# A change to a kernel

A Trainium2 kernel in raw Bass. Each change is traced through the code before it is run; then its result is given, and at the end why.

## The inputs

The reference program's inputs, by name, type and shape:

~~~text
L0_attn_x: float32 [2, 512, 512]
L0_attn_w_q: float32 [512, 512]
L0_attn_w_k: float32 [512, 512]
L0_attn_w_v: float32 [512, 512]
L0_attn_w_o: float32 [512, 512]
L0_ffn_gate_w: float32 [1376, 512]
L0_ffn_up_w: float32 [1376, 512]
L0_ffn_down_w: float32 [512, 1376]
L0_ffn_gate_scale: float32 []
L0_ffn_up_scale: float32 []
L0_ffn_down_scale: float32 []
L1_attn_in_proj_w: float32 [18560, 512]
L1_attn_conv_w: float32 [10240, 1, 4]
L1_attn_conv_b: float32 [10240]
L1_attn_dt_bias: float32 [128]
L1_attn_A_log: float32 [128]
L1_attn_D: float32 [128]
L1_attn_norm_w: float32 [8192]
L1_attn_out_w: float32 [512, 8192]
L1_ffn_lora_A: float32 [8, 16, 512]
L1_ffn_lora_B: float32 [8, 512, 16]
L1_ffn_W: float32 [512, 512]
L1_ffn_bias: float32 [512]
L1_ffn_lora_weights: float32 [8]
~~~

## The kernel

This version passes the check below. Parts that the changes do not touch are left out, as marked.

~~~python
from contextlib import ExitStack
import concourse.bass as bass
import numpy as np
from concourse import mybir
F32 = mybir.dt.float32
F32R = mybir.dt.float32r
ALU = mybir.AluOpType
ACT = mybir.ActivationFunctionType
AX = mybir.AxisListType
P = 128
B, L, D = 2, 512, 512
T = B * L
KT = D // P
NH, DK = 32, 16
HQ = 4
NQUAD = NH // HQ * B
# ... lines 17 to 23 left out
FF = 1376
FT = -(-FF // P)
# ... lines 26 to 30 left out
NTOK = T // CS
NC = L // CS
HU = 8
CU = HU * HP // P
# ... lines 35 to 37 left out
ENTRIES = ["B", "C", "g0", "x0", "x1", "g1", "x2", "x3", "g2", "turn B", "g3", "products",
# ... lines 39 to 55 left out
def after(eng, sem, value):
    if not isinstance(value, int) or value > 0:
        eng.wait_ge(sem, value)
class FeedMarks:
    def __init__(self, nc, ctx, name, raw_slots):
        self.arrived = [ctx.enter_context(nc.semaphore(f"{name}_arrived{s}")) for s in range(raw_slots)]
        self.hi_done = ctx.enter_context(nc.semaphore(f"{name}_hi_done"))
        self.lo_done = ctx.enter_context(nc.semaphore(f"{name}_lo_done"))
class Feed:
    def __init__(self, nc, ctx, name, slots, raw_slots, used, side="left", home=None, marks=None, halves=None):
        self.slots, self.raw_slots, self.used = slots, raw_slots, used
        self.begun = 0
        self.raw = home
        if home is None:
            self.raw = ctx.enter_context(nc.sbuf_tensor(f"{name}_raw", [P, raw_slots, 512], F32, side=side))
        if halves is None:
            halves = [ctx.enter_context(nc.sbuf_tensor(f"{name}_{n}", [P, slots, 512], F32R, side=side))
                      for n in ("hi", "lo")]
        self.hi, self.lo = halves
        marks = FeedMarks(nc, ctx, name, raw_slots) if marks is None else marks
        self.arrived, self.hi_done, self.lo_done = marks.arrived, marks.hi_done, marks.lo_done
# ... lines 77 to 110 left out
def product(pe, out, whi, wlo, xhi, xlo, start, stop):
    pe.matmul(out, wlo, xhi, start=start, stop=False)
# ... lines 113 to 120 stand in the diff
                  "shift_done normed turned hi_done lo_done").split())
        self.x_in = [sem(f"x_in{t}") for t in range(NTOK)]
        sb = lambda n, s: ctx.enter_context(nc.sbuf_tensor(f"ln0_{n}", s, F32))
        self.stats = sb("stats", [P, NTOK, 6])
        self.mv = sb("mean_var", [P, NTOK, 2])
        self.rs = sb("rstd", [P, NTOK])
        self.shift = sb("shift", [P, NTOK])
        self.c, self.x_load, self.x, self.xhi, self.xlo, self.slots = c, x_load, x, xhi, xlo, slots
# ... lines 129 to 142 left out
    def load(self, sp):
        for t in range(NTOK):
            sp.dma_start(self.x[:, t, :], self.x_load[self.tokens(t), :]).then_inc(self.x_in[t], 16)
    def load_vectors(self, sp):
        sp.dma_start(self.c.vec[:], self.c.vec_dram).then_inc(self.vec_in, 16)
# ... lines 148 to 165 left out
    def high(self, act, t):
        act.wait_ge(self.turned, t + 1)
        act.activation(self.xhi[:, :, self.tokens(t)], self.slot(t), ACT.Copy).then_inc(self.hi_done, 1)
    def scalar(self, act, feed):
        for t in range(NTOK + 3):
            if t >= 3:
                self.high(act, t - 3)
            if 1 <= t <= NTOK:
                self.normalise(act, t - 1)
            if t < NTOK:
                self.root(act, t)
            if 3 <= t < 3 + feed.begun:
                feed.split_hi(act, 0, t - 3, 0)
# ... lines 179 to 189 left out
    def low(self, dve, t):
        dve.wait_ge(self.hi_done, t + 1)
        dve.tensor_tensor(self.xlo[:, :, self.tokens(t)], self.slot(t),
                          self.xhi[:, :, self.tokens(t)].bitcast(F32), ALU.subtract).then_inc(self.lo_done, 1)
    def vector(self, dve):
        dve.memset(self.c.eps[:], LN_EPS).then_inc(self.eps_ready, 1)
        for t in range(NTOK + 3):
            if 1 <= t <= NTOK:
                self.scalars(dve, t - 1)
            if t < NTOK:
                self.moments(dve, t)
            if t >= 3:
                self.low(dve, t - 3)
def over_partitions(rows):
    return rows.rearrange("g t -> (g t)").rearrange("(p k) -> p k", p=P)
class Hidden:
    def __init__(self, nc, ctx, h, qs, ks):
        sem = lambda n: ctx.enter_context(nc.semaphore(f"hid_{n}"))
        self.hi_done, self.lo_done = sem("hi_done"), sem("lo_done")
        self.h = h
        part = lambda x: x[:].rearrange("p n j t -> p n (j t)")
        self.hi, self.lo = part(qs), part(ks)
    def high(self, act, k):
        act.activation(self.hi[:, k % 2, :], self.h[:, k, :], ACT.Copy).then_inc(self.hi_done, 1)
    def low(self, dve, k):
        dve.wait_ge(self.hi_done, k + 1)
# ... lines 216 to 223 stand in the diff
        self.stacked = [sem(f"stacked{i}") for i in range(NB)]
        self.qs, self.ks = qs, ks
        self.vs = sb("vs", [P, 2, NC, HQ, 32])
        self.v = sb("v", [P, NTOK, D])
        self.neg_hi, self.neg_lo = sem("neg_hi"), sem("neg_lo")
        self.max_in = [sem(f"max_in{i}") for i in range(NB)]
        self.nmh = sb("nmh", [HQ * 4, 2, P], F32R)
        self.nml = sb("nml", [HQ * 4, 2, P], F32R)
        self.mx = sb("mx", [P, 2, HQ * 4])
        self.nm = sb("nm", [P, 2, HQ * 4])
    def clear(self, pool):
        pool.memset(self.ks[:].bitcast(F32), 1.0).then_inc(self.cleared, 1)
# ... lines 236 to 247 left out
    def row_step(self, pe, rows, it, i, u, deep):
        n = it * NB + i
        if u == 0:
            pe.wait_ge(self.stacked[i], (it + 1) * 12 * 16)
        after(pe, self.max_done, n * 8 + (u - deep + 1))
        qt = u % 4
        for half in range(2):
            at = slice(half * HALF, half * HALF + KSTACK)
            mm = pe.matmul(rows[:, u % deep, half, :], self.qs[at, i, u // 4, qt * P:(qt + 1) * P],
                           self.ks[at, i, u // 4, :], start=True, stop=True)
        mm.then_inc(self.row_sum, 1)
# ... lines 259 to 284 left out
    def neg_max(self, sp, it, i):
        n = it * NB + i
        sp.wait_ge(self.neg_lo, n + 1)
        for r, src in ((0, self.nmh), (1, self.nml)):
            for half in range(2):
                at = half * HALF + KSTACK + r
                sp.dma_start(self.qs[at:at + 1, i, :, :].bitcast(F32)
                             .rearrange("o j (q t) -> o (j q) t", q=4),
                             src[half * 8:half * 8 + 8, i % 2, :].bitcast(F32)).then_inc(self.max_in[i], 16)
    def negate(self, dve, it, i):
        n = it * NB + i
        dve.wait_ge(self.max_done, n * 8 + 8)
# ... lines 297 to 305 stand in the diff
        qk_hi = ctx.enter_context(nc.sbuf_tensor("qk_hi", [P, NR, T], F32R))
# ... lines 307 to 327 stand in the diff
                    sp.dma_start(c.qk_dram[part, n % 2 * KT + n // 2], src[:, n % NR, :].bitcast(F32)
                                 ).then_inc(parts_out[n % NR], 16)
            norm.load(sp)
            feed.begin_load(sp)
            norm.load_vectors(sp)
            for n in range(3 * KT):
                if n >= feed.begun:
                    feed.load(sp, w, W_QKV + n, 0, n)
                if n >= S + 2:
                    parts(n - S - 2)
            for s in parts_out[0:2]:
                sp.wait_ge(s, 32)
            sp.wait_ge(st.cleared, 2)
            for i, n in enumerate(range(3 * KT - S - 2, nqk)):
                st.stack(sp, c, 0, i)
                parts(n)
# ... lines 344 to 354 stand in the diff
                    pe.wait_ge(feed.lo_done, n + 1)
                    if n >= 3:
                        pe.wait_ge(qk_l, n - 2)
                for k in ks:
                    mm = product(pe, ps[:, n % 3, b, :], feed.hi[:, s, k * P:(k + 1) * P],
                                 feed.lo[:, s, k * P:(k + 1) * P], xhi[:, k, b * L:(b + 1) * L],
                                 xlo[:, k, b * L:(b + 1) * L], k == 0, k == KT - 1)
                if b == B - 1:
                    mm.then_inc(tile_done, 1)
            for t in range(NTOK - 2):
                norm.turn(pe, t)
            pe.wait_ge(norm.lo_done, NC)
            half(0, 0, range(KT // 2))
            norm.turn(pe, NTOK - 2)
            half(0, 0, range(KT // 2, KT))
            norm.turn(pe, NTOK - 1)
            half(1, 0)
            pe.wait_ge(norm.lo_done, NTOK)
            half(0, 1)
            half(1, 1)
# ... lines 375 to 386 stand in the diff
                                 k == 0, k == KT - 1)
# ... lines 388 to 399 stand in the diff
                act.activation(qk_hi[:, n % NR, :], ps[:, n % 3, :, :].rearrange("p b t -> p (b t)"),
                               ACT.Copy, scale=scale[n]).then_inc(qk_h, 1)
            norm.scalar(act, feed)
            for n in range(3 * KT):
                if n >= feed.begun:
                    feed.split_hi(act, 0, n, n // feed.raw_slots)
                if n >= S:
                    hi(n - S)
            for t in range(NTOK):
                act.wait_ge(v_sum, t + 1)
                act.activation(v[:, t, :], pv[:, t % 2, :], ACT.Copy).then_inc(v_out, 1)
# ... lines 411 to 418 stand in the diff
                                         scale[n], qk_hi[:, n % NR, :].bitcast(F32),
                                         ALU.mult, ALU.subtract).then_inc(qk_l, 1)
            norm.vector(dve)
            dve.wait_ge(feed.lo_done, feed.begun)
            for n in range(3 * KT):
                if n >= feed.begun:
                    feed.split_lo(dve, 0, n)
                if n >= S:
                    lo(n - S)
            for i in range(2):
                for u in range(8):
                    st.maximum(dve, ps, 0, i, u, 2)
# ... lines 431 to 436 stand in the diff
        for k in (1, 0):
# ... lines 438 to 446 stand in the diff
        half_done, tanh_done, evac_done, scale_set = map(sem, "half_done tanh_done evac_done scale_set".split())
        key_sum, stacked, qs, ks, vs, v = st.key_sum, st.stacked, st.qs, st.ks, st.vs, st.v
        neg_hi, neg_lo, max_in = st.neg_hi, st.neg_lo, st.max_in
        sb = lambda n, s, d=F32: ctx.enter_context(nc.sbuf_tensor(f"att_{n}", s, d))
        pt = sb("pt", [P, 2, HQ, L])
        scales = sb("scales", [P, 3])
        rows = ctx.enter_context(nc.psum_tensor("att_rows", [P, 1, 2, L], F32))
        keys = ctx.enter_context(nc.psum_tensor("att_keys", [P, 2, L], F32))
# ... lines 455 to 461 stand in the diff
            return 2 * (FT - PER * (NIT - 1)) if last else 2 * PER
# ... lines 463 to 469 left out
        def sweep(eng, body):
            body(0, False)
            with eng.Fori(1, NIT - 1) as it:
                body(it, False)
# ... lines 474 to 481 stand in the diff
                src = v[:, i % 2 * NC:(i % 2 + 1) * NC, bass.ds(it * P + i // 2 * 64, 64)]
                pool.tensor_copy(vs[:, i % 2, :, :, 0:DK],
                                 src.rearrange("p t (h d) -> p t h d", h=HQ)).then_inc(v_staged, 1)
            def body(it, last):
                for i in range(NB):
                    stage(it, i)
                    for k in range(8):
# ... lines 489 to 497 stand in the diff
            def weights(it, i, last):
                for k in range(8):
                    for nn, half in ended(i * 8 + k, last):
                        if half == 0:
                            feed.load(sp, w, W_FFN + tile(it, nn + 5), it * (2 * PER), nn + 5)
            def body(it, last):
                for i in range(NB):
                    if not isinstance(it, int) or it > 0 or i > 0:
                        st.neg_max(sp, it, i)
                    if not (last and i >= 1):
                        st.stack(sp, c, *step(it, i, 3))
                    if i > 0:
                        out(it, i - 1)
                        weights(it, i - 1, last)
                    elif not isinstance(it, int) or it > 0:
                        out(it - 1, NB - 1)
                        weights(it - 1, NB - 1, False)
            for n in range(feed.begun, 5):
# ... lines 516 to 523 stand in the diff
                    pe.wait_ge(max_in[i], (it + 1) * 4 * 16)
                after(pe, exp_done, n * 16 + (u - 1))
                kt, j = u // HQ, PAIRED[u % HQ]
                at = slice(j // 2 * HALF, j // 2 * HALF + KSTACK + 2)
                pe.matmul(keys[:, u % 2, :], ks[at, i, j % 2, kt * P:(kt + 1) * P],
                          qs[at, i, j % 2, :], start=True, stop=True).then_inc(key_sum, 1)
            def pv(it, i, kt):
# ... lines 531 to 539 left out
            def gate_up(it, m):
# ... lines 541 to 550 left out
                if k == KT - 1 and p == 2:
                    mm.then_inc(half_done if b == 0 else tile_done, 1)
            def body(it, last):
                for i in range(NB):
                    for k in range(8):
# ... lines 556 to 559 left out
                        if k == 1 and not (last and i == NB - 1):
                            st.turn(pe, c, ptr, *step(it, i, 1))
                        if k == 0 and i > 0:
                            pv(it, i - 1, NC - 1)
                        elif k == 0 and (not isinstance(it, int) or it > 0):
                            pv(it - 1, NB - 1, NC - 1)
                        if k in (2, 4, 6):
# ... lines 567 to 576 stand in the diff
                if i >= 2:
                    dve.wait_ge(out_moved[i % 2], (it * 2 + 1) * 8 * 16)
                elif not isinstance(it, int) or it > 0:
                    dve.wait_ge(out_moved[i % 2], it * 2 * 8 * 16)
                dve.tensor_copy(oe[:, i % 2, :], pvs[:]).then_inc(out_copied, 1)
            def inner(it, nn, b):
                n = tile(it, nn)
                dst = h[:, bass.ds(it * PER + nn // 2, 1), b * L:(b + 1) * L].rearrange("p j t -> p (j t)")
                if nn % 2 == 0:
                    dve.wait_ge(tanh_done, it * (2 * PER) + (nn + b + 1))
                    dve.scalar_tensor_tensor(dst, dst, 1.0, gu[:, b, :], ALU.add, ALU.mult).then_inc(evac_done, 1)
                else:
                    dve.wait_ge(half_done if b == 0 else tile_done, n + 1)
                    dve.wait_ge(evac_done, n * 2 + (b - 1))
                    dve.scalar_tensor_tensor(dst, gu[:, b, :], scales[:, 1:2], dst, ALU.mult, ALU.mult
                                             ).then_inc(evac_done, 1)
            def body(it, last):
                for i in range(NB):
                    for k in range(8):
# ... lines 596 to 602 left out
                        if k == 3 and not (last and i == NB - 1):
                            st.low(dve, ptr, *step(it, i, 1))
                        if k == 7 and not (last and i >= NB - 2):
                            st.negate(dve, *step(it, i, 2))
                        for nn, b in ended(kk - 1, last) if kk else ():
                            inner(it, nn, b)
                        if last and i == NB - 1 and k in (4, 5):
# ... lines 610 to 615 stand in the diff
            dve.wait_ge(scale_set, 2)
            dve.tensor_tensor(scales[:, 1:2], scales[:, 0:1], scales[:, 2:3], ALU.mult).then_inc(scale_set, 1)
# ... lines 618 to 625 stand in the diff
                act.wait_ge(key_sum, n * 16 + (u + 1))
                after(act, pv_step, n * NC + (kt - 1))
                act.activation(pt[:, kt % 2, PAIRED[u % HQ], :], keys[:, u % 2, :], ACT.Exp).then_inc(exp_done, 1)
            def gate(it, nn, b):
                n = tile(it, nn)
                act.wait_ge(half_done if b == 0 else tile_done, n + 1)
                dst = h[:, bass.ds(it * PER + nn // 2, 1), b * L:(b + 1) * L].rearrange("p j t -> p (j t)")
                act.activation(dst, gu[:, b, :], ACT.Tanh, scale=scales[:, 0:1]).then_inc(tanh_done, 1)
            def events(it, kk, last):
                for nn, b in ended(kk, last):
                    if nn % 2 == 0:
# ... lines 637 to 642 stand in the diff
                    for u in range(16):
                        exps(it, i, u)
# ... lines 645 to 647 left out
                        if last and i == NB - 1 and u in (6, 8):
                            act.wait_ge(key_sum, NQUAD * 16 - 2 * 16)
                            hid.high(act, u // 2 - 3)
                        if u == 4 and not (last and i == NB - 1):
# ... lines 652 to 659 stand in the diff
         stats_done, var_done, std_done, rstd_done, scaled, turned, hi_done, lo_done, x_turned, x_copied) = map(
            sem, ("recip normed a_hi_done a_lo_done o_hi_done x_in summed added "
                  "stats_done var_done std_done rstd_done scaled turned hi_done lo_done x_turned x_copied").split())
        att_in = [sem(f"att_in{k}") for k in range(2)]
        x_out = [sem(f"x_out{k}") for k in range(2)]
        sb = lambda n, s, d=F32: ctx.enter_context(nc.sbuf_tensor(f"down_{n}", s, d))
        h_hi, h_lo = hid.hi, hid.lo
# ... lines 667 to 677 left out
        ps = ctx.enter_context(nc.psum_tensor("down_ps", [P, NTOK, D], F32))
        FIRST = 2 * FT
        OUT = FIRST + FT
# ... lines 681 to 701 stand in the diff
                    ssm_feed.begin_load(sp)
            sp.wait_ge(a_lo_done, KT)
            sp.wait_ge(h_lo_done, 4)
            sp.dma_start(x1, c.x_rows.rearrange("(n p) d -> p n d", p=P)).then_inc(x_in, 16)
            for t in range(NTOK):
                sp.wait_ge(x_copied, t + 1)
                sp.dma_start(c.x1_dram[:, :, tokens(t)], xt[:, t % 2, :, :]).then_inc(x_out[t % 2], 16)
        def tensor(pe, dt_tile, first_tile):
            for k in range(FT):
                n = FIRST + k
                pe.wait_ge(feed.lo_done, n + 1)
# ... lines 713 to 718 stand in the diff
            def turn_norm(t):
                pe.wait_ge(scaled, t + 1)
# ... lines 721 to 748 left out
        def scalar(act):
            def h_high(k):
                act.wait_ge(tile_done, FIRST + k - 1)
# ... lines 752 to 772 left out
            def high(t):
                act.wait_ge(turned, t + 1)
                act.activation(xhi[:, :, tokens(t)], turned_tile(t), ACT.Copy).then_inc(hi_done, 1)
# ... lines 776 to 788 left out
        def vector(dve):
# ... lines 790 to 813 left out
            def add(t):
# ... lines 815 to 817 left out
                dve.tensor_tensor(x1[:, t, :], x1[:, t, :], ps[:, t, :], ALU.add).then_inc(added, 1)
# ... lines 819 to 840 left out
        def gpsimd(pool):
            for n in range(FIRST + 2, OUT):
                feed.split_lo(pool, 0, n)
            for k in range(KT):
                n = OUT + k
                pool.wait_ge(o_hi_done, k + 1)
                pool.tensor_tensor(o_lo[:, k, :], feed.raw[:, n % feed.raw_slots, :], o_hi[:, k, :].bitcast(F32),
                                   ALU.subtract).then_inc(feed.lo_done, 1)
            dt_feed.begin_lo(pool)
            ssm_feed.begin_lo(pool)
        self.sync, self.tensor, self.scalar, self.vector, self.gpsimd = sync, tensor, scalar, vector, gpsimd
        self.first_tokens = lambda pe: pe.wait_ge(lo_done, NTOK // B)
        self.all_tokens = lambda pe: pe.wait_ge(lo_done, NTOK)
        self.bank_free = lambda pe, bank: pe.wait_ge(x_copied, bank + 1)
        def sums_written(eng):
# ... lines 856 to 862 stand in the diff
         seg_done, exp_done, cecl_done, st_done, y_done, states_done, decayed,
         state_done, t2_done, g_done, sq_done, sqa_done, sqs_done, cb_sum, cb_done,
         bt_turned, bt_done, c_copied, var_sum, var_done, var_out) = map(
            sem, (
# ... lines 867 to 870 left out
        dt_act, dt_dve, dt_turned, dt_copied, cum_out, par_out = map(
            sem, "dt_act dt_dve dt_turned dt_copied cum_out par_out".split())
        pre_done = sem("pre_done")
        rms_in, rms_sum, rms_std, rms_inv, rms_out = map(sem, "rms_in rms_sum rms_std rms_inv rms_out".split())
        cum_in = [sem(f"cum_in{i}") for i in range(2)]
# ... lines 876 to 881 stand in the diff
        gt = sb("gt", [P, 2, CU, T])
# ... lines 883 to 921 left out
        FIRST = ENTRIES.index("x4")
# ... lines 923 to 1010 left out
        o.tiles_done = lambda eng: eng.wait_ge(tile_done, after_tiles)
        o.unit0_gated = lambda eng: eng.wait_ge(g_done, G * NS - NTOK)
        o.unit0_summed = lambda eng: eng.wait_ge(t2_done, G * NS - NTOK)
        o.unit1_gated = lambda eng: eng.wait_ge(g_done, G * NS)
        o.unit1_summed = lambda eng, early=0: eng.wait_ge(t2_done, G * NS - early)
        o.scores_read = lambda eng: eng.wait_ge(y_done, G * NS)
        o.weights_split = lambda eng: eng.wait_ge(feed.lo_done, G * GT + NPRE + 1)
        o.base_copied = lambda eng: eng.wait_ge(pre_done, KT)
        o.squares_copied = lambda eng: eng.wait_ge(var_done, 2 * G)
        o.turn_read = lambda eng: eng.wait_ge(xp_done, G * NS)
        o.rstd_written = lambda eng: eng.wait_ge(rms_out, 16)
        o.squares_written = lambda eng: eng.wait_ge(var_out, 2 * G * B * 16)
        def groups_written(eng, groups):
            for q in g_out:
                eng.wait_ge(q, groups * (NS // 2) * 16)
        o.groups_written = groups_written
        out = Output(nc, ctx, c, w, marks, o, x_out)
        block = ctx.enter_context(nc.Block())
# ... lines 1029 to 1032 left out
        def _(sp):
# ... lines 1034 to 1037 left out
            def sums(g, s):
                arrays = 2 if s % NC > 0 else 1
                after(sp, seg_done, g * NS + (s - 1))
                after(sp, cecl_done, g * NCA + (carry(s - 1) if s > 0 else -1))
                src = c.cum_dram[s % NTOK, 0:arrays, bass.ds(g * (2 * HU) + s // NTOK * HU, HU), :]
                sp.dma_start(cumb[:, s % 2, 0:arrays, :, :], src.partition_broadcast(P)).then_inc(cum_in[s % 2], 16)
# ... lines 1044 to 1055 left out
            def squares_out(g, unit):
                sp.wait_ge(var_done, g * 2 + (unit + 1))
# ... lines 1058 to 1063 stand in the diff
                    weight((0, e))
                if e == 8:
                    down.sums_written(sp)
# ... lines 1067 to 1084 left out
            def body(g, last):
                for s in range(NS):
# ... lines 1087 to 1101 left out
                    if last and s == 8:
                        sp.wait_ge(var_out, 2 * (G - 1) * B * 16)
# ... lines 1104 to 1121 left out
        def _(pe):
# ... lines 1123 to 1135 left out
            def entry(g, e, batches=range(B)):
# ... lines 1137 to 1139 left out
                if is_tile(e):
# ... lines 1141 to 1148 left out
                    if batches[-1] == B - 1:
                        mm.then_inc(tile_done, 1)
# ... lines 1151 to 1213 left out
            def dt_product(pe, b):
                down.bank_free(pe, B + b)
                if b == 0:
                    pe.wait_ge(dt_feed.lo_done, 1)
                    down.first_tokens(pe)
                for k in range(KT):
                    mm = product(pe, pp[:, 1, b, :], dt_feed.hi[:, 0, k * P:(k + 1) * P],
                                 dt_feed.lo[:, 0, k * P:(k + 1) * P], xhi[:, k, b * L:(b + 1) * L],
                                 xlo[:, k, b * L:(b + 1) * L], k == 0, k == KT - 1)
                if b == B - 1:
                    mm.then_inc(dt_tile, 1)
# ... lines 1225 to 1230 stand in the diff
            first_tile(pe, 1)
            for e in range(1, FIRST):
# ... lines 1233 to 1269 left out
        def _(act):
# ... lines 1271 to 1273 left out
            def first_tap(g, e):
                g, e = place(g, e)
                act.wait_ge(tile_done, g * GT + (rank(e, is_tile) + 1))
# ... lines 1277 to 1284 left out
            def copy_pre(i):
                act.wait_ge(tile_done, G * GT + (i + 1))
# ... lines 1287 to 1294 left out
            def silu(g, e):
# ... lines 1296 to 1300 left out
                else:
                    act.wait_ge(tile_done, g * GT + (rank(e, is_tile) + 1))
# ... lines 1303 to 1330 left out
            def copy_squares(k, unit):
                act.wait_ge(var_sum, k + 1)
                act.activation(sqs[0:32 * B, unit, 0:L], p_state[0:32 * B, :], ACT.Copy).then_inc(var_done, 1)
            def lora_high():
                act.wait_ge(dt_dve, 6 + NTOK)
                act.wait_ge(tile_done, G * GT + LORA + 1)
# ... lines 1337 to 1342 stand in the diff
            act.activation(e_, z, ACT.Abs).then_inc(dt_act, 1)
            act.wait_ge(dt_act, 2)
# ... lines 1345 to 1412 left out
        def _(dve):
# ... lines 1414 to 1489 left out
            def lora_low():
                for b in range(B):
# ... lines 1492 to 1497 stand in the diff
            for e in range(FIRST):
                if e == DT_SUM:
# ... lines 1500 to 1510 left out
                    dve.tensor_scalar(lc[:], c.vec[:, V_LORA:V_LORA + 1], 2.0, None, ALU.mult).then_inc(dt_dve, 1)
# ... lines 1512 to 1554 left out
        def _(pool):
# ... lines 1556 to 1593 left out
                pool.tensor_tensor(sqs[:, s // NTOK, t * CS:(t + 1) * CS], sq[:, 0, :], sq[:, 1, :], ALU.add
                                   ).then_inc(sqs_done, 1)
# ... lines 1596 to 1601 stand in the diff
            for r in range(feed.begun, rank(FIRST, is_tile) + AHEAD):
                low((0, r))
# ... lines 1604 to 1627 left out
class OutMarks:
    def __init__(self, nc, ctx):
        sem = lambda n: ctx.enter_context(nc.semaphore(f"out_{n}"))
        (self.tile_done, self.sq_in, self.eps_set, self.std, self.rstd, self.rstd_out, self.rstd_in, self.x_in,
         self.scaled, self.g_hi_done, self.g_lo_done, self.added, self.stored, self.sq_sum,
         self.base_added, self.rest_in, self.sums_done, self.lora_hi, self.lora_lo) = several = [sem(n) for n in (
            "tile_done sq_in eps_set std rstd rstd_out rstd_in x_in scaled g_hi_done g_lo_done added stored "
            "sq_sum base_added rest_in sums_done lora_hi lora_lo").split()]
        self.g_in = [sem(f"g_in{i}") for i in range(4)]
        self.feed = FeedMarks(nc, ctx, "out", 4)
        self.cleared = [*several, *self.g_in, *self.feed.arrived, self.feed.hi_done, self.feed.lo_done]
class OutHomes:
    pass
class Output:
    NR, NQ, NB = 4, 2, 2 * CU
    def __init__(self, nc, ctx, c, w, m, homes, x_out):
        self.c, self.w, self.m, self.o, self.x_out = c, w, m, homes, x_out
        self.feed = Feed(nc, ctx, "out", 4, 4, m.tile_done, home=homes.raw, marks=m.feed, halves=(homes.hi, homes.lo))
        sb = lambda n, s: ctx.enter_context(nc.sbuf_tensor(f"out_{n}", s, F32))
        self.sums = sb("sums", [P, T // P])
        self.halves = sb("halves", [P, 2, T // P])
        self.eps = sb("eps", [P, 1])
    def load_w(self, sp, n):
        self.feed.load(sp, self.w, W_OUT + NPRE + 1 + n, 0, n)
    def load_g(self, sp, n):
        after(sp, self.m.scaled, n - self.NR + 1)
        sp.dma_start(self.o.graw[n % self.NR], self.c.g_dram[n]).then_inc(self.m.g_in[n % self.NR], 16)
# ... lines 1655 to 1666 left out
    def sync(self, sp, squares_out):
# ... lines 1668 to 1671 left out
        for n in range(G * NB):
# ... lines 1673 to 1688 left out
            if n == NB:
                sp.wait_ge(m.rstd, 1)
                sp.dma_start(over_partitions(c.rs_dram[G - 1:G]), self.sums[:]).then_inc(m.rstd_out, 16)
# ... lines 1692 to 1697 left out
        for k, _, cols in o.pairs:
            done += 1
            sp.wait_ge(m.added, done)
            sp.dma_start(self.x_out[k * P:(k + 1) * P, cols], o.x[:, k, cols]).then_inc(m.stored, 16)
        sp.wait_ge(m.stored, done * 16)
    def tensor(self, pe, last_squares):
        m, o, NB, NQ, feed = self.m, self.o, self.NB, self.NQ, self.feed
# ... lines 1705 to 1715 left out
        pe.wait_ge(m.lora_lo, B)
# ... lines 1717 to 1725 left out
        for n in range(G * NB):
            pe.wait_ge(m.g_lo_done, n + 1)
            pe.wait_ge(feed.lo_done, n + 1)
            if n == 0:
# ... lines 1730 to 1735 left out
                gated(n, SQ).then_inc(m.tile_done, 1)
            elif n < G * NB - 1:
                for bank in (0, 2, 4, 6, 1, 3, 5, 7):
                    mm = gated(n, bank)
                mm.then_inc(m.tile_done, 1)
# ... lines 1741 to 1756 left out
    def scalar(self, act, last_square, copy_squares):
        m, NB = self.m, self.NB
        self.g_high(act, 0)
        last_square()
        for n in range(G * NB):
            if n > 0:
                self.high(act, n)
            if n == 4:
                act.wait_ge(m.eps_set, 1)
                act.wait_ge(m.sq_sum, 1)
                act.activation(self.sums[:], self.sums[:], ACT.Sqrt, scale=1.0 / GS, bias=self.eps[:, 0:1]
                               ).then_inc(m.std, 1)
            if n + 1 < G * NB:
                self.g_high(act, n + 1)
            if n == 0:
                copy_squares()
    def vector(self, dve):
        c, m, o, NB, NR, NQ = self.c, self.m, self.o, self.NB, self.NR, self.NQ
        def low(n):
            self.feed.split_lo(dve, 0, n, c.vec[:, V_NW + n:V_NW + n + 1])
        def scale_g(n):
            dve.wait_ge(m.g_in[n % NR], (n // NR + 1) * 16)
            after(dve, m.g_lo_done, n - NQ + 1)
            dve.tensor_tensor(o.gs[:, n % NQ, :], o.graw[n % NR], o.rs[n // NB], ALU.mult).then_inc(m.scaled, 1)
# ... lines 1781 to 1789 left out
        for n in range(G * NB):
# ... lines 1791 to 1794 left out
            if n == 5:
                dve.wait_ge(m.std, 1)
                dve.reciprocal(self.sums[:], self.sums[:]).then_inc(m.rstd, 1)
# ... lines 1798 to 1815 left out
        for n, (k, bank, cols) in enumerate(o.pairs):
            dve.wait_ge(m.sums_done, n + 1)
            dve.scalar_tensor_tensor(o.x[:, k, cols], bank, c.vec[:, V_OB + k:V_OB + k + 1], o.x[:, k, cols],
# ... lines 1819 to 1825 stand in the diff
    c.qk_dram = scratch("qk_parts", (2, 2 * KT, P, T))
    c.qk_rows = c.qk_dram.rearrange("a (s n) p t -> a s (n p) t", s=2)
# ... lines 1828 to 1835 left out
    with ExitStack() as ctx:
        sb = lambda cx, n, s, d=F32, side="left": cx.enter_context(nc.sbuf_tensor(n, s, d, side=side))
        c.ident, c.ones = sb(ctx, "ident", [P, P]), sb(ctx, "ones", [P, P])
        c.causal = sb(ctx, "causal", [P, P])
# ... lines 1840 to 1846 stand in the diff
            with ExitStack() as cx:
                ffn_done = sem(cs, "ffn_tile_done")
                ffn_feed = Feed(nc, cx, "ffn", 3, 3, ffn_done, marks=FeedMarks(nc, cs, "ffn", 3))
                ffn_feed.begin(2, w, W_FFN)
                att_moved = [sem(cs, f"att_moved{i}") for i in range(2)]
# ... lines 1852 to 1873 stand in the diff
        m = m.reshape(-1, P, KT, P)
# ... lines 1875 to 1877 left out
    def padded(m):
        return np.concatenate([m, np.zeros((FT * P - FF, m.shape[1]), m.dtype)])
    gate, up = cols(padded(a["L0_ffn_gate_w"])), cols(padded(a["L0_ffn_up_w"]))
    down = rows(padded(np.ascontiguousarray(a["L0_ffn_down_w"].T)))
# ... lines 1882 to 1900 left out
    vec = np.concatenate([
# ... lines 1902 to 1919 left out
~~~

## The check

Each version is built for the chip and then run in the instruction-level simulator with its race detector on. The run must end, and the outputs must be finite and agree with the reference within bounds. A version can fail by a data race, a semaphore race, a deadlock, NaN or inf, wrong values, a read of memory that it has not written, or a refusal by the build. The simulator fills memory that was never written with NaN and refuses most reads of bytes that still belong to an earlier tile.

## Change 1, to the kernel above

~~~diff
--- before.py
+++ after.py
@@ -113,8 +113,8 @@
     pe.matmul(out, whi, xlo, start=False, stop=False)
     return pe.matmul(out, whi, xhi, start=False, stop=stop)
 class FirstNorm:
-    def __init__(self, nc, ctx, c, x_load, x, xhi, xlo, slots):
-        sem = lambda n: ctx.enter_context(nc.semaphore(f"ln0_{n}"))
+    def __init__(self, nc, semaphores, ctx, c, x_load, x, xhi, xlo, slots):
+        sem = lambda n: semaphores.enter_context(nc.semaphore(f"ln0_{n}"))
         (self.const_ready, self.vec_in, self.eps_ready, self.stats_done, self.var_done, self.std_done, self.rstd_done,
          self.shift_done, self.normed, self.turned, self.hi_done, self.lo_done) = map(
             sem, ("const_ready vec_in eps_ready stats_done var_done std_done rstd_done "
@@ -216,8 +216,8 @@
         dve.tensor_tensor(self.lo[:, k % 2, :], self.h[:, k, :], self.hi[:, k % 2, :].bitcast(F32), ALU.subtract
                           ).then_inc(self.lo_done, 1)
 class Stacks:
-    def __init__(self, nc, ctx, qs, ks):
-        sem = lambda n: ctx.enter_context(nc.semaphore(f"stk_{n}"))
+    def __init__(self, nc, semaphores, ctx, qs, ks):
+        sem = lambda n: semaphores.enter_context(nc.semaphore(f"stk_{n}"))
         sb = lambda n, s, d=F32: ctx.enter_context(nc.sbuf_tensor(f"stk_{n}", s, d))
         self.cleared, self.key_sum = sem("cleared"), sem("key_sum")
         self.row_sum, self.max_done, self.neg_done, self.neg_t = map(sem, "row_sum max_done neg_done neg_t".split())
@@ -297,9 +297,9 @@
         after(dve, self.neg_t, n - 1)
         dve.tensor_scalar(self.nm[:, i % 2, :], self.mx[:, i % 2, :], -1.0, None, ALU.mult
                           ).then_inc(self.neg_done, 1)
-def emit_qkv(nc, c, w, x_load, xhi, xlo, st, feed, tile_done, next_feed):
-    with ExitStack() as ctx:
-        sem = lambda n: ctx.enter_context(nc.semaphore(f"qkv_{n}"))
+class Projections:
+    def __init__(self, nc, semaphores, ctx, c, w, x_load, xhi, xlo, st, feed, tile_done, next_feed):
+        sem = lambda n: semaphores.enter_context(nc.semaphore(f"qkv_{n}"))
         qk_h, qk_l, v_sum, v_out = map(sem, "qk_h qk_l v_sum v_out".split())
         NR = 3
         parts_out = [sem(f"parts_out{i}") for i in range(NR)]
@@ -307,21 +307,18 @@
         qk_lo = ctx.enter_context(nc.sbuf_tensor("qk_lo", [P, NR, T], F32R))
         ps = ctx.enter_context(nc.psum_tensor("qkv_ps", [P, 3, B, L], F32))
         pv = ctx.enter_context(nc.psum_tensor("qkv_pv", [P, 2, 512], F32))
-        norm = FirstNorm(nc, ctx, c, x_load, st.v, xhi, xlo, (pv[:, 0, :], pv[:, 1, :], ps[:, 2, 0, :], ps[:, 2, 1, :]))
-        block = ctx.enter_context(nc.Block())
+        norm = FirstNorm(nc, semaphores, ctx, c, x_load, st.v, xhi, xlo, (pv[:, 0, :], pv[:, 1, :], ps[:, 2, 0, :], ps[:, 2, 1, :]))
         nqk = 2 * KT
         scale = [DK ** -0.5, 1.0] * KT
         v, S = st.v, feed.slots
         ptr = ps[:, 2, 0, :]
         HELD = NTOK // 2
-        @block.gpsimd
-        def _(pool):
+        def gpsimd(pool):
             norm.constants(pool)
             feed.begin_lo(pool)
             st.clear(pool)
             next_feed.begin_lo(pool)
-        @block.sync
-        def _(sp):
+        def sync(sp):
             def parts(n):
                 sp.wait_ge(qk_l, n + 1)
                 for part, src in enumerate((qk_hi, qk_lo)):
@@ -344,11 +341,7 @@
             next_feed.begin_load(sp)
             st.stack(sp, c, 0, NB - 2)
             st.neg_max(sp, 0, 0)
-            sp.wait_ge(norm.vec_in, 16)
-            for i, s in enumerate(parts_out):
-                sp.wait_ge(s, len(range(i, nqk, NR)) * 32)
-        @block.tensor
-        def _(pe):
+        def tensor(pe):
             def half(n, b, ks=range(KT)):
                 s = n % S
                 if b == 0 and ks[0] == 0:
@@ -375,12 +368,17 @@
             for n in range(2, nqk):
                 for b in range(B):
                     half(n, b)
+            def maxima(t):
+                for u in (2 * t, 2 * t + 1):
+                    st.row_step(pe, ps, 0, u // 8, u % 8, 2)
             for t in range(NTOK):
                 if t >= 2:
                     pe.wait_ge(v_out, t - 1)
                 for k in range(KT):
                     if t == 0:
                         pe.wait_ge(feed.lo_done, nqk + k + 1)
+                    if t > 0 and k == 1:
+                        maxima(t)
                     s = (nqk + k) % S
                     mm = product(pe, pv[:, t % 2, :], xhi[:, k, t * P:(t + 1) * P],
                                  xlo[:, k, t * P:(t + 1) * P], feed.hi[:, s, :], feed.lo[:, s, :],
@@ -388,12 +386,10 @@
                 mm.then_inc(v_sum, 1)
                 if t == 0:
                     pe.wait_ge(qk_l, nqk)
-                for u in (2 * t, 2 * t + 1):
-                    st.row_step(pe, ps, 0, u // 8, u % 8, 2)
+                    maxima(t)
                 if t == HELD:
                     st.turn(pe, c, ptr, 0, 0)
-        @block.scalar
-        def _(act):
+        def scalar(act):
             def hi(n):
                 act.wait_ge(tile_done, n + 1)
                 after(act, parts_out[n % NR], n // NR * 32)
@@ -411,8 +407,7 @@
                 if t == HELD:
                     st.high(act, ptr, 0, 0)
                     next_feed.begin_hi(act)
-        @block.vector
-        def _(dve):
+        def vector(dve):
             def lo(n):
                 dve.wait_ge(qk_h, n + 1)
                 dve.scalar_tensor_tensor(qk_lo[:, n % NR, :], ps[:, n % 3, :, :].rearrange("p b t -> p (b t)"),
@@ -431,6 +426,14 @@
                     if (i, u) == (1, 1):
                         st.low(dve, ptr, 0, 0)
                 st.negate(dve, 0, i)
+        self.sync, self.tensor, self.scalar, self.vector, self.gpsimd = sync, tensor, scalar, vector, gpsimd
+        def parts_written(eng):
+            for i, s in enumerate(parts_out):
+                eng.wait_ge(s, len(range(i, nqk, NR)) * 32)
+        self.parts_written = parts_written
+        self.vectors_in = lambda eng: eng.wait_ge(norm.vec_in, 16)
+        self.values_summed = lambda eng: eng.wait_ge(v_sum, NTOK)
+        self.values_out = lambda eng: eng.wait_ge(v_out, NTOK)
 def move_sums(sp, c, oe, out_moved, it, i):
     r = it * P + i // 2 * 64
     for j in range(HQ):
@@ -438,9 +441,9 @@
             sp.dma_start(c.att_dram[k, bass.ds(r + j * DK, DK), i % 2 * L:(i % 2 + 1) * L],
                          oe[32 * j + DK * k:32 * j + DK * (k + 1), i % 2, :]
                          ).then_inc(out_moved[i % 2], 16)
-def emit_attention(nc, c, w, xhi, xlo, st, hid, feed, tile_done, out_moved, oe):
-    with ExitStack() as ctx:
-        sem = lambda n: ctx.enter_context(nc.semaphore(f"att_{n}"))
+class Attention:
+    def __init__(self, nc, semaphores, ctx, c, w, xhi, xlo, st, hid, feed, tile_done, out_moved, oe, projections):
+        sem = lambda n: semaphores.enter_context(nc.semaphore(f"att_{n}"))
         exp_done, pv_step, out_copied, v_staged = map(
             sem, "exp_done pv_step out_copied v_staged".split())
         h = hid.h
@@ -455,7 +458,6 @@
         pvs = ctx.enter_context(nc.psum_tensor("att_pv", [P, L], F32))
         ptr = ctx.enter_context(nc.psum_tensor("att_tr", [P, 512], F32))
         gu = ctx.enter_context(nc.psum_tensor("att_gu", [P, B, L], F32))
-        block = ctx.enter_context(nc.Block())
         STEPS = NB * 8
         MM = 3 * KT * B
         def tiles(last):
@@ -474,8 +476,7 @@
             body(NIT - 1, True)
         def step(it, i, d):
             return it + (i + d) // NB, (i + d) % NB
-        @block.gpsimd
-        def _(pool):
+        def gpsimd(pool):
             def stage(it, i):
                 n = it * NB + i
                 after(pool, pv_step, (n - 1) * NC)
@@ -489,9 +490,9 @@
                         for nn, half in ended(i * 8 + k, last):
                             if half == 0:
                                 feed.split_lo(pool, it * (2 * PER), nn + 2)
+            projections.values_out(pool)
             sweep(pool, body)
-        @block.sync
-        def _(sp):
+        def sync(sp):
             def out(it, i):
                 sp.wait_ge(out_copied, it * NB + i + 1)
                 move_sums(sp, c, oe, out_moved, it, i)
@@ -516,8 +517,7 @@
                 feed.load(sp, w, W_FFN + n, 0, n)
             sweep(sp, body)
             weights(NIT - 1, NB - 1, True)
-        @block.tensor
-        def _(pe):
+        def tensor(pe):
             def key_step(it, i, u):
                 n = it * NB + i
                 if u == 0:
@@ -567,10 +567,10 @@
                             pv(it, i, k // 2 - 1)
                         for m in products(i * 8 + k, last):
                             gate_up(it, m)
+            projections.values_out(pe)
             sweep(pe, body)
             pv(NIT - 1, NB - 1, NC - 1)
-        @block.vector
-        def _(dve):
+        def vector(dve):
             def out(it, i):
                 n = it * NB + i
                 dve.wait_ge(pv_step, n * NC + NC)
@@ -610,6 +610,9 @@
                             hid.low(dve, k - 4)
                 for nn, b in ended(STEPS - 1, last):
                     inner(it, nn, b)
+            projections.vectors_in(dve)
+            projections.values_summed(dve)
+            projections.parts_written(dve)
             sc = lambda k: c.vec[:, V_SC + k:V_SC + k + 1]
             dve.tensor_scalar(scales[:, 0:1], sc(0), 0.5, None, ALU.mult).then_inc(scale_set, 1)
             dve.tensor_tensor(scales[:, 2:3], sc(1), sc(2), ALU.mult).then_inc(scale_set, 1)
@@ -618,8 +621,7 @@
             dve.wait_ge(scale_set, 3)
             sweep(dve, body)
             out(NIT - 1, NB - 1)
-        @block.scalar
-        def _(act):
+        def scalar(act):
             def exps(it, i, u):
                 n = it * NB + i
                 kt = u // HQ
@@ -637,6 +639,7 @@
                         gate(it, nn, b)
                     if b == 0:
                         feed.split_hi(act, it * (2 * PER), nn + 2, it * (2 * PER // feed.raw_slots) + (nn + 2) // feed.raw_slots)
+            projections.parts_written(act)
             act.wait_ge(scale_set, 3)
             def body(it, last):
                 for i in range(NB):
@@ -652,8 +655,11 @@
                             st.high(act, ptr, *step(it, i, 1))
                 events(it, STEPS - 1, last)
             sweep(act, body)
+        self.sync, self.tensor, self.scalar, self.vector, self.gpsimd = sync, tensor, scalar, vector, gpsimd
+        self.last_sums_copied = lambda eng: eng.wait_ge(out_copied, NQUAD)
+        self.last_tile_read = lambda eng: eng.wait_ge(evac_done, 2 * FT * B)
 class Down:
-    def __init__(self, nc, semaphores, ctx, c, w, xhi, xlo, hid, feed, tile_done, att_moved, oe, dt_feed, ssm_feed):
+    def __init__(self, nc, semaphores, ctx, c, w, xhi, xlo, hid, feed, tile_done, att_moved, oe, dt_feed, ssm_feed, attention):
         sem = lambda n: semaphores.enter_context(nc.semaphore(f"down_{n}"))
         h, h_hi_done, h_lo_done = hid.h, hid.hi_done, hid.lo_done
         (recip, normed, a_hi_done, a_lo_done, o_hi_done, x_in, summed, added,
@@ -681,21 +687,22 @@
         tokens = lambda t: slice(t * CS, (t + 1) * CS)
         turned_tile = lambda t: ps[:, t, :].rearrange("p (k n) -> p k n", k=KT)
         def sync(sp):
-            def attention(k):
+            def sums(k):
                 if k == 1:
                     sp.wait_ge(h_lo_done, 2)
                 after(sp, a_lo_done, k - 1)
                 for part in range(2):
                     sp.dma_start(parts(k)[:, part, :], c.att_dram[part, k * P:(k + 1) * P, :]
                                  ).then_inc(att_in[k % 2], 16)
+            attention.last_sums_copied(sp)
             move_sums(sp, c, oe, att_moved, NIT - 1, NB - 1)
             for s in att_moved:
                 sp.wait_ge(s, NQUAD // 2 * 2 * HQ * 16)
-            attention(0)
+            sums(0)
             for n in range(FIRST + 5, OUT + KT):
                 feed.load(sp, w, W_FFN + n, 0, n)
                 if n in (FIRST + 5, FIRST + 7, FIRST + 9):
-                    attention((n - FIRST - 3) // 2)
+                    sums((n - FIRST - 3) // 2)
                 if n == FIRST + 11:
                     sp.wait_ge(h_lo_done, 7)
                     dt_feed.begin_load(sp)
@@ -713,6 +720,10 @@
                 pe.wait_ge(h_lo_done, k + 1)
                 q = n % feed.slots
                 for t in range(NTOK):
+                    if k == 0 and t == 4:
+                        attention.last_sums_copied(pe)
+                    if k == 0 and t == 6:
+                        attention.last_tile_read(pe)
                     mm = product(pe, ps[:, t, :], h_hi[:, k % 2, tokens(t)], h_lo[:, k % 2, tokens(t)],
                                  feed.hi[:, q, :], feed.lo[:, q, :], k == 0, False)
                 mm.then_inc(tile_done, 1)
@@ -856,7 +867,7 @@
             for q in x_out:
                 eng.wait_ge(q, NTOK // 2 * 16)
         self.sums_written = sums_written
-def emit_ssm(nc, c, w, xhi, xlo, feed, tile_done, dt_feed, dt_tile, semaphores, down, x_out):
+def emit_ssm(nc, c, w, xhi, xlo, feed, tile_done, dt_feed, dt_tile, semaphores, retired, stages, down, x_out):
     with ExitStack() as ctx:
         sem = lambda n: semaphores.enter_context(nc.semaphore(f"ssm_{n}"))
         (tap_done, taps, conv_done, x_done, gate_done, turned, xp_done, xw_done,
@@ -876,6 +887,7 @@
         g_out = [sem(f"g_out{i}") for i in range(2)]
         gpar_in = [sem(f"gpar_in{i}") for i in range(2)]
         dec_in = [sem(f"dec_in{i}") for i in range(2)]
+        retired.close()
         marks = OutMarks(nc, semaphores)
         sb = lambda n, s: ctx.enter_context(nc.sbuf_tensor(f"ssm_{n}", s, F32))
         xc = sb("xc", [P, 2, CU, T])
@@ -1058,6 +1070,8 @@
                 for b in range(B):
                     sp.dma_start(c.var_dram[unit, bass.ds(g, 1), b * L:(b + 1) * L],
                                  sqs[32 * b:32 * b + 1, unit, 0:L]).then_inc(var_out, 16)
+            for stage in stages:
+                stage.sync(sp)
             down.sync(sp)
             for e in range(rank(FIRST, is_tile) + AHEAD + 2):
                 if e >= feed.begun:
@@ -1225,6 +1239,8 @@
             def first_tile(pe, b):
                 down.bank_free(pe, b)
                 entry(0, 0, range(b, b + 1))
+            for stage in stages:
+                stage.tensor(pe)
             down.tensor(pe, dt_product, first_tile)
             down.all_tokens(pe)
             dt_product(pe, 1)
@@ -1337,6 +1353,8 @@
                 for b in range(B):
                     act.activation(h_hi[b], pp[:, (NE + LORA) % 2, b, :], ACT.Copy, scale=lc[:, 0:1]
                                    ).then_inc(marks.lora_hi, 1)
+            for stage in stages:
+                stage.scalar(act)
             down.scalar(act)
             act.activation(na[:], c.vec[:, V_ALOG:V_ALOG + 1], ACT.Exp).then_inc(dt_act, 1)
             act.wait_ge(dt_dve, 1)
@@ -1492,6 +1510,8 @@
                     dve.wait_ge(marks.lora_hi, b + 1)
                     dve.scalar_tensor_tensor(h_lo[b], pp[:, (NE + LORA) % 2, b, :], lc[:, 0:1], h_hi[b].bitcast(F32),
                                              ALU.mult, ALU.subtract).then_inc(marks.lora_lo, 1)
+            for stage in stages:
+                stage.vector(dve)
             down.vector(dve)
             dve.wait_ge(dt_tile, 1)
             dve.tensor_scalar(z, slot(1), c.vec[:, V_DTB:V_DTB + 1], None, ALU.add).then_inc(dt_dve, 1)
@@ -1596,6 +1616,8 @@
             def low(r):
                 gg, rr = r
                 feed.split_lo(pool, gg * GT, rr)
+            for stage in stages:
+                stage.gpsimd(pool)
             down.gpsimd(pool)
             for s in marks.cleared:
                 pool.sem_clear(s)
@@ -1819,7 +1841,7 @@
                                      ALU.add, ALU.add).then_inc(m.added, 1)
 class Constants:
     pass
-def build(nc, w, vec, x_rows, x_out, upto=99):
+def build(nc, w, vec, x_rows, x_out):
     c = Constants()
     c.vec_dram, c.x_rows = vec, x_rows
     scratch = lambda n, s: nc.dram_tensor(n, s, F32).ap()
@@ -1840,7 +1862,7 @@
         c.eps, c.vec = sb(ctx, "eps", [P, 1]), sb(ctx, "vectors", [P, NV])
         xhi, xlo = sb(ctx, "xhi", [P, KT, T], F32R), sb(ctx, "xlo", [P, KT, T], F32R)
         sem = lambda cx, n: cx.enter_context(nc.semaphore(n))
-        with ExitStack() as cs:
+        with ExitStack() as cs, ExitStack() as retired:
             ssm_done, dt_done = sem(cs, "ssm_tile_done"), sem(cs, "dt_tile_done")
             ssm_feed = Feed(nc, cs, "ssm", 3, 3, ssm_done)
             dt_feed = Feed(nc, cs, "dtw", 1, 1, dt_done, home=())
@@ -1852,22 +1874,23 @@
                 qs = sb(cx, "stk_qs", [P, NB, HQ // 2, L], F32R)
                 ks = sb(cx, "stk_ks", [P, NB, HQ // 2, L], F32R)
                 with ExitStack() as cy:
-                    st = Stacks(nc, cy, qs, ks)
+                    st = Stacks(nc, cs, cy, qs, ks)
                     with ExitStack() as cz:
-                        qkv_done = sem(cz, "qkv_tile_done")
-                        qkv_feed = Feed(nc, cz, "qkv", 4, 4, qkv_done)
+                        qkv_done = sem(retired, "qkv_tile_done")
+                        qkv_feed = Feed(nc, cz, "qkv", 4, 4, qkv_done, marks=FeedMarks(nc, retired, "qkv", 4))
                         qkv_feed.begin(3, w, W_QKV)
-                        emit_qkv(nc, c, w, x_rows, xhi, xlo, st, qkv_feed, qkv_done, ffn_feed)
+                        projections = Projections(nc, retired, cz, c, w, x_rows, xhi, xlo, st, qkv_feed, qkv_done, ffn_feed)
                     h = sb(cx, "ffn_h", [P, FT, T], F32, "right")
                     hid = Hidden(nc, cs, h, qs, ks)
                     oe = ssm_feed.raw[:, 0:2, :]
-                    emit_attention(nc, c, w, xhi, xlo, st, hid, ffn_feed, ffn_done, att_moved, oe)
-                if upto <= 1: return
+                    attention = Attention(nc, cs, cy, c, w, xhi, xlo, st, hid, ffn_feed, ffn_done, att_moved, oe,
+                                          projections)
                 dt_feed.raw = h[:, 6:7, 0:512]
                 ssm_feed.begin(3, w, W_SSM)
                 dt_feed.begin(1, w, W_DT)
-                down = Down(nc, cs, cx, c, w, xhi, xlo, hid, ffn_feed, ffn_done, att_moved, oe, dt_feed, ssm_feed)
-            emit_ssm(nc, c, w, xhi, xlo, ssm_feed, ssm_done, dt_feed, dt_done, cs, down, x_out)
+                down = Down(nc, cs, cx, c, w, xhi, xlo, hid, ffn_feed, ffn_done, att_moved, oe, dt_feed, ssm_feed,
+                            attention)
+            emit_ssm(nc, c, w, xhi, xlo, ssm_feed, ssm_done, dt_feed, dt_done, cs, retired, (projections, attention), down, x_out)
 def layout(i):
     a = {k: np.ascontiguousarray(v) for k, v in i.items()}
     def cols(m):
~~~

### Trace

1. The hunks, in order.
 - FirstNorm, Stacks: semaphores move to an outer stack; tensors stay.
 - emit_qkv becomes `Projections`: own Block gone, and SP's closing waits on `vec_in` and `parts_out` gone.
 - PE: the `row_step` pair of t > 0 moves to k == 1 of the value product (`ps` slots 0 and 1, `pv` banks).
 - New helpers `parts_written`, `vectors_in`, `values_summed`, `values_out`.
 - emit_attention becomes `Attention`: `values_out` on Pool and PE, three waits on DVE, `parts_written` on ACT.
 - `Down`: `last_sums_copied` on SP and PE, `last_tile_read` on PE; `attention(k)` renamed `sums(k)`.
 - emit_ssm: `retired.close()` before `OutMarks`; every engine runs both stages first.
 - build: stacks `retired`, `cs`; `upto` dropped.

2. Moved maxima. The trips are t=0: u=0,1 after `pe.wait_ge(qk_l, nqk)`; t=1: u=2,3 at k=1; t=4: u=8,9; t=7: u=14,15. The pair is emitted once per t, since the tail call is inside `if t == 0`. Does it break the open group in `pv[:, t % 2, :]`? `ps` is [P,3,B,L] fp32, six banks, and `pv` two others. The Trainium skill's PSUM page confines a first-matmul clear to its own bank, so the group survives.

3. Can the earlier position deadlock? At t=4, u=8 waits `stacked[1]` at 192, which SP loads without needing `v_sum`, and `max_done` at 7. u=9 waits 8. The turn follows at t == HELD. ACT's high comes after value copy 4, whose `v_sum` 5 precedes the turn. DVE reaches `st.low` after maximum (1,1), which needs row step 9, already issued. At t=5, u=10 and 11 wait `max_done` 9 and 10, both produced before `st.low`. No cycle.

4. SBUF reuse at the first boundary. The projection scope holds raw, hi and lo (8 KiB each), `qk_hi` and `qk_lo` (12 KiB each) and the norm's vectors. `pt` (16 KiB), `scales` and `h` (44 KiB) may lie over them. The first write is DVE's to `scales`, behind `vectors_in`, `values_summed` (`v_sum` 8: PE has read all weights) and `parts_written` (24 transfers weighted by 32: slots 0 and 1 hold three tiles, 96; slot 2 two, 64). That closes the DMA reads of `qk_hi` and `qk_lo`. ACT writes `pt` and `h` after `act.wait_ge(scale_set, 3)`, so it inherits the DVE waits. DVE writes `h` only after `tanh_done`.

5. `v` and `vs`. Pool stages `vs` from `v`, written by ACT's copies; `projections.values_out(pool)` waits 8 of 8. Closed.

6. SP lost its wait on `parts_out`. Can a stack read `qk_dram` early? `stack` for it=0 needs tiles n=0 and n=1, covered by `for s in parts_out[0:2]: sp.wait_ge(s, 32)`. `step(0,0,3)` is still (0,3). `step(0,1,3)` is (1,0), reading rows from 128 on: n=2 and n=3. It also overwrites slot 0 of `qs`, which key steps of (0,0) read. The body of `stack` is left out; a wait there on `key_sum` 16 would imply `exp_done`, since a key step waits `exp_done` at u-1, and ACT produces those after `parts_written(act)`. In addition, SP issues `neg_max(0,1)` first, waiting `neg_lo` 2, which DVE's `st.low` raises at k == 3 after DVE's own `parts_written`. That printed chain closes it without the unseen body.

7. PSUM at the first boundary, in allocation order: `rows` over banks 0-1, `keys` 2-3, `att_pv` 4, `att_tr` 5, `gu` 6-7. `gu` replaces `pv`, read by ACT; `values_out(pe)` closes. Bank 4 was the turn's `ptr`, read by `st.high` and `st.low` at n=0; `neg_max(0,0)` waits `neg_lo` and the first key step waits `max_in[0]` 64. Bank 5 held the second half of tile slot 2, covered by `qk_l` nqk.

8. Banks 2-3 are the narrow place. The projection maximum of i=1, u=7 (global 15) reads `ps` slot 1, the same two banks. Does `key_step(0,0,0)` wait for it? `max_in[0]` comes from n=0 only, and `v_out` says nothing about DVE's maximum of i=1, u=7. But a `row_step` with deep 1 for n=2, u=0 waits `max_done` at 16, which covers every maximum. The order of that call and the first key step stands in lines left out (556-559). If the row step comes first, this closes; if not, a race is possible. Printed lines show no fault with certainty. The same wait covers banks 0-1.

9. Attention to Down. `ps` takes all eight banks. Banks 0-1 and 5: their last reads precede the last key steps through `max_in`. Banks 2-3: the last exponentials must precede the last value product on PE, whose wait is left out. Bank 4 is guarded by `last_sums_copied(pe)` at t == 4, `out_copied` 16 of NQUAD 16. Banks 6-7 are guarded by `last_tile_read` at t == 6: two per hidden tile, `2 * FT * B` = 44, matching tiles 0..21 times two halves. MATMULs start and complete in program order, so earlier PE writes are done.

10. SBUF into Down. SP waits `last_sums_copied(sp)` before moving `oe`, hence all reads of `pt` and `vs` are done before it fetches `att_dram` into Down's tensors; the DVE and ACT work that follows depends on `att_in`. Each completion wait counts the full total, as the DMA page of the Trainium skill requires. `ssm_feed.begin_load`, which overwrites `oe`, stays behind the `att_moved` waits.

11. Semaphore reuse. Retired are 1 tile mark, 6 feed marks, 20 norm marks and 7 projection marks, 34 in all. `OutMarks` wants 19+4+6 = 29. If those numbers come back, Pool's `for s in marks.cleared: pool.sem_clear(s)` must follow every old use. The last old uses are `v_out` waits (PE, Pool), `parts_out` waits (DVE, ACT), and `v_sum` and `vec_in` on DVE. Pool clears after `down.gpsimd`, which waits `o_hi_done` from ACT deep in Down, itself behind PE, DVE and SP work of the attention. All `parts_out` increments are awaited in full. Ordered. Which number a new semaphore gets is the builder's business and not printed.

12. Deadlock across the joined queues. SP's `neg_max(0,0)` needs `neg_lo` 1 (step 3). The loads of hidden tiles 2 to 4 need raw slots freed by Pool's `begin_lo`, before its `values_out`. ACT's `parts_written` needs only SP's DMAs, issued earlier than `neg_max`. The stages run in the same order on all five engines. No cycle.

13. Weighing. No certain fault was found. The riskiest new access is the first key step into banks 2-3 while DVE may still read the last row maxima; the row step's `max_done` 16 closes it if it is issued first, as the left-out lines decide. The forecast is that the version passes, with a PSUM race as the main alternative.

Verdict before the run: it passes the check (chance of passing: 69 in 100).

### Result

The version passed the check. It also gave the right result on a Trainium2 chip.

## Why change 1 passed

A near version failed with a data race:

~~~text
RaceCondition: Single-core race (core 0)
WRITE(down_ratio) without proper synchronization with prior op WRITE(att_pt) which is Activation instruction #369, but this WRITE is only synchronized with Activation instructions through #364. The current op is SDMA packets on HWDGE queue of SP (qSPDynamicHW) engines 0,1,2,3,4,5,6,7,8,9,10,11,12,13,14,15 (#448 on engine 0).
Prior Instruction I-15020 : ACT Activation wait:S[att_pv_step]>=62 out=[dt.float32@att_pt_set+2048:[[4096, 128], [1, 512]]] in=[dt.float32@att_keys_set:[[1024, 128], [1, 512]], 0, 1, 0] func=ActivationFunctionType.Exp  update:S[att_exp_done]++1
[cut]
~~~

From that version to this one:

~~~diff
--- before.py
+++ after.py
@@ -695,4 +695,5 @@
                     sp.dma_start(parts(k)[:, part, :], c.att_dram[part, k * P:(k + 1) * P, :]
                                  ).then_inc(att_in[k % 2], 16)
+            attention.last_sums_copied(sp)
             move_sums(sp, c, oe, att_moved, NIT - 1, NB - 1)
             for s in att_moved:
~~~

The easiest place to break was SP's first work for `Down`. Once the attention's Block is gone, nothing printed makes SP wait for attention to end. The line that keeps it right is `attention.last_sums_copied(sp)`, which waits `out_copied` 16 (NQUAD). DVE's last copy comes after `pv_step` 64, so after the last value product. That product's own wait on the exponentials is left out.

The near version lacks only that line. SP's last wait on `out_copied` is then for 15, from `out(it, i - 1)`; the weight loads that follow it do not wait on `out_copied`. The `att_moved` waits (1024 each) count finished transfers; they do not show that `oe` was copied or `pt` finished. The message ties to this: the Exp waits `att_pv_step` 62 = 15·4 + 2, so quad 15, `kt` 3, slot 1 of `pt`. SP is synchronized only through Activation #364, before this #369. The later op is SP's transfer into `down_ratio`, likely the one in `sums(k)`.

`move_sums` would likewise read `oe` before its last copy; the message does not name that pair.

The rule comes from the code and message: with no Block between the two stages, new tensors over old bytes that another engine accessed last need a wait or an explicit drain that covers that last access. The DMA page adds that a semaphore wait happens on the issuing sequencer before dispatch, so the wait must stand ahead of the `dma_start`.

The trace in hindsight. Step 10 decided it: the wait before `move_sums` covers `pt`, `vs` and `oe`. Step 4's "24 transfers weighted by 32" is false: 8 tiles weigh 32 each, 16 transfers, totals 96, 96, 64. Step 6's "closes it" covers only the DRAM read; `neg_lo` 2 does not show that 16 key steps have read `qs` slot 0, and `stack`'s body is left out. Step 12's "hidden tiles 2 to 4 need raw slots freed" is false for tile 2: with two begun and three slots, it takes fresh slot 2. Steps 8 and 9 rested on left-out lines for banks 2-3, step 10 partly on `att_in` waits not printed; the simulator pass settles these doubts for the checker, and the chip's right result shows no harm in that run.

To carry over. When two stages lose the Block between them and the second's tensors lie over the first's, check on each issuing queue, DMA above all, that a wait covers the first stage's final access; a wait on transfer completions does not show that the transferred data was ready.
